# A change to a kernel

A Trainium2 kernel in raw Bass. Each change is traced through the code before it is run; then its result is given, and at the end why.

## The inputs

From the reference program:

~~~python
kernel_name = 'mk_sandwich_d2_jaxref_r8_3f8e07'
~~~

The reference program's inputs, by name, type and shape:

~~~text
L0_attn_x: float32 [1, 2048, 128]
L0_attn_w_qkv: float32 [384, 128]
L0_attn_w_proj: float32 [128, 128]
L0_attn_b_proj: float32 [128]
L0_ffn_gate_w: float32 [8, 128]
L0_ffn_expert_w: float32 [8, 128, 128]
L1_attn_Wq: float32 [128, 128]
L1_attn_bq: float32 [128]
L1_attn_Wk: float32 [128, 128]
L1_attn_bk: float32 [128]
L1_attn_Wv: float32 [128, 128]
L1_attn_bv: float32 [128]
L1_attn_Wo: float32 [128, 128]
L1_attn_bo: float32 [128]
L1_ffn_w_router: float32 [128, 8]
L1_ffn_w_gating: float32 [128, 8]
L1_ffn_w_gate: float32 [8, 128, 512]
L1_ffn_w_up: float32 [8, 128, 512]
L1_ffn_w_down: float32 [8, 512, 128]
~~~

## The kernel

This version passes the check below. Parts that the changes do not touch are left out, as marked.

~~~python
import concourse.bass as bass
from concourse import mybir
from contextlib import ExitStack
FP32 = mybir.dt.float32
BF16 = mybir.dt.bfloat16
ALU = mybir.AluOpType
ACT = mybir.ActivationFunctionType
AX = mybir.AxisListType
P = 128
N = 2048
NT = N // P
C = 512
NC = N // C
TC = C // P
H = 16
HD = P // H
SCALE = HD ** -0.5
NE = 8
# ... lines 19 to 23 left out
PARTS = 3
ROWS = PARTS * PARTS * HD
NAT_ROWS = 96
SHIFT_ROW = 96
T_ROWS = SHIFT_ROW + PARTS
class Chain:
    def __init__(self, sem):
        self.sem, self.n, self.turn, self.per, self.start = sem, 0, None, 0, 0
    def enter(self, turn, per):
        self.turn, self.per, self.start = turn, per, self.n
    def leave(self, turns):
        assert self.n - self.start == self.per, (self.n - self.start, self.per)
        self.n, self.turn = self.start + self.per * turns, None
    def value(self):
        return self.n if self.turn is None else self.turn * self.per + self.n
def sandwich(nc, x_in, w_qkv, w_proj, b_proj, gate_w, expert_w, Wq, bq, Wk, bk, Wv, bv, Wo, bo,
             w_router, w_gating, w_gate, w_up, w_down, out):
    ctx = ExitStack()
    with ctx:
        def sb(name, shape, dt=FP32):
            return ctx.enter_context(nc.sbuf_tensor(name, shape, dt))
        sems = {}
        def sem(name):
            if name not in sems:
                sems[name] = ctx.enter_context(nc.semaphore(name))
            return sems[name]
        X = sb("X", [P, NT, P])
        XN = sb("XN", [P, NT, P])
        XT = sb("XT", [P, N])
        ON = sb("ON", [P, NT, P])
        ident = sb("ident", [P, P])
        identb = sb("identb", [P, P], BF16)
        mask_nat = sb("mask_nat", [P, P], BF16)
        mask_t = sb("mask_t", [P, P], BF16)
        WT = sb("WT", [P, 16, P])
        gateT = sb("gateT", [P, NE])
        rgw = sb("rgw", [P, 2, NE])
        bias_bc = sb("bias_bc", [P, 3, P])
        bias_qk = sb("bias_qk", [P, 2])
        Wg = sb("Wg", [P, NE, F])
        Wu = sb("Wu", [P, NE, F])
# ... lines 65 to 82 stand in the diff
        expo = sb("expo", [P, NT, 2, NE])
        lred = sb("lred", [P, NT, 2])
        linv = sb("linv", [P, NT, 2])
        cw = sb("cw", [P, NT, NE])
        cwT = sb("cwT", [P, P])
        tie = sb("tie", [P, TC, NE])
        sc_max = sb("sc_max", [P, TC])
        sc_hit = sb("sc_hit", [P, TC, NE])
        onehot = sb("onehot", [P, TC, NE])
        A = sb("A", [P, 20480])
        V = A[:, 0:2048].rearrange("p (t h d) -> p t h d", t=NT, h=H)
        VH = [A[:, 2048 + 512 * s:2560 + 512 * s].rearrange("p (t d) -> p t d", t=NT)
              for s in range(2)]
        QS = [A[:, 8192 + 1024 * s:8192 + 1024 * (s + 1)].bitcast(BF16) for s in range(2)]
        KS = [A[:, 10240 + 1024 * s:10240 + 1024 * (s + 1)].bitcast(BF16) for s in range(2)]
        QP = A[:, 12288:15360].bitcast(BF16).rearrange("p (a n) -> p a n", a=PARTS)
        KP = A[:, 15360:18432].bitcast(BF16).rearrange("p (a n) -> p a n", a=PARTS)
        QF = [A[:, 18432 + C * i:18432 + C * (i + 1)] for i in range(2)]
        QR = [A[:, 19456 + C * i:19456 + C * (i + 1)] for i in range(2)]
# ... lines 102 to 105 left out
        HB = [A[:, 8192 + C * i:8192 + C * (i + 1)] for i in range(4)]
        SG = [A[:, 10240 + C * i:10240 + C * (i + 1)] for i in range(4)]
        XC = [A[:, 12288 + C * i:12288 + C * (i + 1)] for i in range(2)]
# ... lines 109 to 111 left out
        PS = ctx.enter_context(nc.psum_tensor("PS", [P, 8 * C], FP32))
        def bank(i, n=1):
            return PS[:, i * C:(i + n) * C]
        QD = [nc.dram_tensor(f"q_parts{l}", (PARTS, P, N), BF16, kind="Internal").ap() for l in range(2)]
        KD = [nc.dram_tensor(f"k_parts{l}", (PARTS, P, N), BF16, kind="Internal").ap() for l in range(2)]
        CD = nc.dram_tensor("cw_rows", (NE, N), FP32, kind="Internal").ap()
        link_sem = sem("dve_link")
        link_chain = Chain(link_sem)
        var_chain, std_chain = Chain(sem("var_ready")), Chain(sem("std_ready"))
        act_norms = [Chain(sem("var_ready")), Chain(sem("std_ready"))]
        def dve_link(dve, ins):
            link_chain.n += 1
            ins.then_inc(link_chain.sem, 1)
            dve.wait_ge(link_chain.sem, link_chain.value())
        def hold_wait():
            nc.vector.tensor_copy(held[:, 1:2], held[:, 0:1])
        def dve_norm(dve, src, ready=None):
            hold_wait()
            for t in range(TC):
                ins = nc.vector.bn_stats(stats[:, t, :], src(t))
            dve_link(dve, ins)
# ... lines 133 to 135 left out
            dve_link(dve, ins)
            var_chain.n += 1
            nc.vector.tensor_scalar(var_eps[:, :], mv[:, :, 1], LN_EPS, None, ALU.add).then_inc(var_chain.sem, 1)
            std_chain.n += 1
            dve.wait_ge(std_chain.sem, std_chain.value())
            dve_link(dve, nc.vector.reciprocal(rstd[:, :], std[:, :]))
        def dve_scale(dst, src, t):
            return nc.vector.tensor_scalar(dst, src, mv[:, t, 0:1], rstd[:, t:t + 1],
                                           ALU.subtract, ALU.mult)
        def act_std(act):
# ... lines 146 to 148 left out
            act.wait_ge(v.sem, v.value())
# ... lines 150 to 152 left out
        def chunk_of(buf, c):
            return buf[:, bass.ds(c * TC, TC), :]
        def cols(c, t=0, n=C):
            return bass.ds(c * C + t * P, n)
        def loop(eng, chains, per, turns=NC):
            class L:
                def __enter__(s):
                    s.f = eng.Fori(0, turns)
                    i = s.f.__enter__()
                    for ch, p in zip(chains, per):
                        ch.enter(i, p)
                    return i
                def __exit__(s, *a):
                    for ch in chains:
                        if a[0] is None:
# ... lines 168 to 179 stand in the diff
                    pieces = []
                    for k in range(k0, min(k0 + 2 * C, n), C):
                        w = min(C, n - k)
# ... lines 183 to 208 stand in the diff
            def steps(self, n):
                return self.g * (2 * STEPS[self.l]) + n
# ... lines 211 to 433 stand in the diff
                q = bass.AP(QD[l].tensor, head * (HD * N) + a * P * N, [[0, PARTS], [N, HD], [1, N]])
                k = bass.AP(KD[l].tensor, head * (HD * N), [[P * N, PARTS], [N, HD], [1, N]])
# ... lines 436 to 459 stand in the diff
                for t in range(TC):
                    ins = dve_scale(tile_of(XN, c, t), tile_of(X, c, t), t)
                ins.then_inc(sem(f"xn_ready{l}"), 1)
            with loop(dve, [link_chain], [6]) as c:
                for i, parts in ((0, QP), (1, KP)):
                    dve.wait_ge(sem(f"qk_biased{l}"), c * 2 + (i + 1))
                    p = [parts[:, a, cols(c)] for a in range(PARTS)]
                    dve_link(dve, nc.vector.tensor_copy(p[0], QF[i]))
                    dve_link(dve, nc.vector.tensor_tensor(QR[i], QF[i], p[0], ALU.subtract))
                    dve_link(dve, nc.vector.tensor_copy(p[1], QR[i]))
                    nc.vector.tensor_tensor(p[2], QR[i], p[1], ALU.subtract).then_inc(sem(f"parts_ready{l}"), 1)
                dve.wait_ge(sem(f"v_ready{l}"), c + 1)
                dst = V[:, bass.ds(c * TC, TC), :, 0:HD]
                src = bank(3).rearrange("p (t h d) -> p t h d", t=TC, h=H)
                if l == 0:
                    ins = nc.vector.tensor_copy(dst, src)
                else:
                    b = bias_bc[:, 1, :].rearrange("p (h d) -> p h d", h=H).unsqueeze(1).broadcast_to((P, TC, H, HD))
                    ins = nc.vector.tensor_tensor(dst, src, b, ALU.add)
                ins.then_inc(sem(f"v_taken{l}"), 1)
        def pe_transposes(src, b):
            for t in range(TC):
                ins = nc.tensor.transpose(PS[:, b * C + t * P:b * C + (t + 1) * P], src(t), ident[:, :])
            return ins
        def pe_front(pe, l):
            for c in range(NC):
# ... lines 486 to 489 left out
                for i, w in ((0, W_Q[l]), (1, W_K[l])):
                    pe.wait_ge(sem(f"qk_biased{l}"), c * 2)
                    nc.tensor.matmul(bank(1 + i), WT[:, w, :], XT[:, cols(c)], start=True, stop=True)\
                        .then_inc(sem(f"qk_ready{l}"), 1)
                pe.wait_ge(sem(f"v_taken{l}"), c)
                for t in range(TC):
                    ins = nc.tensor.matmul(PS[:, 3 * C + t * P:3 * C + (t + 1) * P], XT[:, cols(c, t, P)],
                                           WT[:, W_V[l], :], start=True, stop=True)
                ins.then_inc(sem(f"v_ready{l}"), 1)
        def act_front(act, l):
            with loop(act, act_norms, [1, 1]) as c:
                act_std(act)
            with act.Fori(0, NC) as c:
                act.wait_ge(sem(f"x_transposed{l}"), c + 1)
                nc.scalar.copy(XT[:, cols(c)], bank(0)).then_inc(sem(f"xt_ready{l}"), 1)
                for i in range(2):
                    act.wait_ge(sem(f"qk_ready{l}"), c * 2 + (i + 1))
                    act.wait_ge(sem(f"parts_ready{l}"), c * 2)
                    if l == 0:
                        ins = nc.scalar.copy(QF[i], bank(1 + i))
                    else:
                        ins = nc.scalar.activation(QF[i], bank(1 + i), ACT.Identity, bias=bias_qk[:, i:i + 1])
                    ins.then_inc(sem(f"qk_biased{l}"), 1)
        def sp_front(sp, l):
            with sp.Fori(0, NC) as c:
                for i, (parts, dst) in enumerate(((QP, QD[l]), (KP, KD[l]))):
                    sp.wait_ge(sem(f"parts_ready{l}"), c * 2 + (i + 1))
                    sp.dma_start(dst[:, :, cols(c)].rearrange("a p n -> p a n"), parts[:, :, cols(c)])\
                        .then_inc(sem(f"parts_stored{l}"), 16)
        def pe_project(pe, l):
            pe.wait_ge(asem(l, "o_used"), H * NC)
            for c in range(NC):
                pe.wait_ge(sem(f"ot_ready{l}"), c)
                pe_transposes(lambda t: tile_of(ON, c, t), 0).then_inc(sem(f"ot_transposed{l}"), 1)
                pe.wait_ge(sem(f"ot_ready{l}"), c + 1)
                pe.wait_ge(sem(f"y_taken{l}"), c)
                for t in range(TC):
                    ins = nc.tensor.matmul(PS[:, C + t * P:C + (t + 1) * P], XT[:, cols(c, t, P)],
                                           WT[:, W_O[l], :], start=True, stop=True)
                ins.then_inc(sem(f"y_ready{l}"), 1)
        def act_project(act, l):
            with loop(act, act_norms, [1, 1]) as c:
                act.wait_ge(sem(f"ot_transposed{l}"), c + 1)
                nc.scalar.copy(XT[:, cols(c)], bank(0)).then_inc(sem(f"ot_ready{l}"), 1)
                act_std(act)
        def dve_project(dve, l):
            bias = bias_bc[:, 0 if l == 0 else 2, :].unsqueeze(1).broadcast_to((P, TC, P))
            with loop(dve, [link_chain, var_chain, std_chain], [5, 1, 1]) as c:
                dve.wait_ge(sem(f"y_ready{l}"), c + 1)
                ins = nc.vector.tensor_tensor(chunk_of(XN, c), bank(1).rearrange("p (t n) -> p t n", t=TC), bias,
# ... lines 540 to 549 left out
        def dve_pick(dve):
# ... lines 551 to 555 left out
            with loop(dve, [link_chain, var_chain, std_chain], [4 + 2 * TC + 5, 1, 1]) as c:
# ... lines 557 to 567 left out
                for t in range(TC):
# ... lines 569 to 571 left out
                    nc.vector.tensor_tensor(picked, b, oh, ALU.mult).then_inc(sem("pick_taken"), 1)
# ... lines 573 to 599 left out
        def act_pick(act):
            with loop(act, act_norms, [1, 1]) as c:
                act_std(act)
            with loop(act, act_norms, [1, 1]) as c:
                act.wait_ge(sem("pick_transposed"), c + 1)
                nc.scalar.copy(XT[:, cols(c)], bank(0)).then_inc(sem("pick_xt"), 1)
                act_std(act)
        def dve_mix(dve):
# ... lines 608 to 617 left out
            nc.vector.tensor_tensor(logit[:, :, :, :], lg, bc(lred[:, :, :]), ALU.subtract).then_inc(sem("mix_shifted"), 1)
# ... lines 619 to 626 left out
            nc.vector.tensor_tensor(cw[:, :, :], cw[:, :, :], lred[:, :, 1].unsqueeze(2).broadcast_to((P, NT, NE)),
                                    ALU.mult).then_inc(sem("mix_cw"), 1)
# ... lines 629 to 636 left out
        def dve_mix_chunk(dve, cc, k):
            c = cc * 2 + k
            def weighted(e):
# ... lines 640 to 645 left out
                nc.vector.tensor_tensor(XC[e % 2], XT[:, cols(c)], CWB[k][:, e, :], ALU.mult).then_inc(sem("mix_xc"), 1)
            weighted(0)
            for i in range(32):
# ... lines 649 to 654 left out
                nc.vector.tensor_tensor(HB[i % 4], SG[i % 4], bank(4 + i % 2), ALU.mult).then_inc(sem("mix_h"), 1)
            dve.wait_ge(sem("mix_back"), c + 1)
            nc.vector.tensor_copy(chunk_of(XN, c), bank(0).rearrange("p (t n) -> p t n", t=TC)).then_inc(sem("mix_got"), 1)
# ... lines 658 to 662 left out
            nc.vector.tensor_tensor(chunk_of(X, c), chunk_of(X, c), chunk_of(XN, c), ALU.add).then_inc(sem("x_final"), 1)
        def act_mix(act):
            with loop(act, act_norms, [1, 1]) as c:
                act_std(act)
            with act.Fori(0, NC) as c:
                act.wait_ge(sem("mix_transposed"), c + 1)
                nc.scalar.copy(XT[:, cols(c)], bank(0)).then_inc(sem("mix_xt"), 1)
# ... lines 670 to 674 left out
            nc.scalar.copy(cwT[:, :], bank(0)[:, 0:P]).then_inc(sem("cw_rows"), 1)
            with loop(act, act_norms, [1, 1]) as c:
                for i in range(32):
# ... lines 678 to 680 left out
                    nc.scalar.activation(SG[i % 4], bank(2 + i % 2), ACT.Silu).then_inc(sem("mix_silu"), 1)
                act.wait_ge(sem("mix_down"), c * 32 + 32)
                nc.scalar.copy(o_sb[:, 0, :], bank(6)).then_inc(sem("mix_out"), 1)
                act_std(act)
        def pe_mix(pe):
            for c in range(NC):
# ... lines 687 to 690 left out
                for t in range(TC):
                    ins = nc.tensor.matmul(PS[:, bass.ds(c * (TC * 2 * NE) + (C + t * 2 * NE), 2 * NE)],
# ... lines 693 to 696 left out
            nc.tensor.transpose(bank(0)[:, 0:P], cw[:, :, :].rearrange("p t e -> p (t e)"), ident[:, :])\
                .then_inc(sem("cw_transposed"), 1)
            with pe.Fori(0, NC) as c:
                def down(i):
# ... lines 701 to 704 left out
                    nc.tensor.matmul(bank(6), Wd[:, i, :], HB[i % 4], start=i == 0, stop=i == 31)\
                        .then_inc(sem("mix_down"), 1)
                for i in range(32):
                    e, f = divmod(i, FB)
                    pe.wait_ge(sem("mix_silu"), c * 32 + (i - 1 if i >= 2 else 0))
                    nc.tensor.matmul(bank(2 + i % 2), Wg[:, e, f * P:(f + 1) * P], XT[:, cols(c)], start=True, stop=True)\
# ... lines 711 to 714 left out
                    nc.tensor.matmul(bank(4 + i % 2), Wu[:, e, f * P:(f + 1) * P], XC[e % 2], start=True, stop=True)\
# ... lines 716 to 722 left out
                pe_transposes(lambda t: o_sb[:, 0, t * P:(t + 1) * P], 0).then_inc(sem("mix_back"), 1)
        def sp_mix(sp):
            sp.wait_ge(sem("x_transposed1"), NC)
            sp.wait_ge(asem(1, "o_used"), H * NC)
            sp.dma_start(Wd[:, :, :], w_down.rearrange("e (f p) h -> p (e f) h", p=P)).then_inc(sem("wd_loaded"), 16)
            sp.wait_ge(sem("cw_rows"), 1)
            for t in range(NT):
                sp.dma_start(CD[:, t * P:(t + 1) * P], cwT[t * NE:(t + 1) * NE, :]).then_inc(sem("cw_stored"), 16)
            sp.wait_ge(sem("cw_stored"), NT * 16)
            out_v = out[0].rearrange("(t p) d -> p t d", p=P)
            def load(c):
                if c >= 2:
                    sp.wait_ge(sem("mix_xc"), 1 + (c - 1) * NE)
                src = bass.AP(CD.tensor, c * C, [[0, P], [N, NE], [1, C]])
                sp.dma_start(CWB[c % 2], src).then_inc(sem(f"cw_loaded{c % 2}"), 16)
            load(0)
            load(1)
            for c in range(NC):
# ... lines 741 to 743 left out
                sp.dma_start(out_v[:, c * TC:(c + 1) * TC, :], chunk_of(X, c)).then_inc(sem("stored"), 16)
# ... lines 745 to 748 left out
        def _(sp):
            sp.dma_start(X[:, :, :], x_in[0].rearrange("(t p) d -> p t d", p=P)).then_inc(sem("x_loaded"), 16)
# ... lines 751 to 755 left out
            for i, b in enumerate((b_proj, bv, bo)):
                sp.dma_start(bias_bc[:, i, :], b.partition_broadcast(P)).then_inc(sem("b_loaded"), 16)
            for i, b in enumerate((bq, bk)):
                sp.dma_start(bias_qk[:, i:i + 1], b.rearrange("(p a) -> p a", a=1)).then_inc(sem("b_loaded"), 16)
            for i, w in enumerate((w_router, w_gating)):
                sp.dma_start(rgw[:, i, :], w).then_inc(sem("b_loaded"), 16)
            sp.dma_start(Wg[:, :, :], w_gate.rearrange("e h f -> h e f")).then_inc(sem("wgu_loaded"), 16)
            sp.dma_start(Wu[:, :, :], w_up.rearrange("e h f -> h e f")).then_inc(sem("wgu_loaded"), 16)
            sp_front(sp, 0)
            sp_attention(sp, 0)
            sp_front(sp, 1)
            sp_attention(sp, 1)
            sp_mix(sp)
        @block.gpsimd
        def _(pool):
            nc.gpsimd.memset(ident[:, :], 0.0).then_inc(sem("zeroed"), 1)
# ... lines 772 to 778 stand in the diff
            nc.gpsimd.affine_select(out=mask_nat[:, :], in_=mask_nat[:, :], compare_op=ALU.is_ge, fill=MASKED, base=0,
                                    pattern=[[-1, P]], channel_multiplier=1).then_inc(sem("consts"), 1)
            nc.gpsimd.affine_select(out=mask_t[:, :], in_=mask_t[:, :], compare_op=ALU.is_ge, fill=MASKED, base=0,
                                    pattern=[[1, P]], channel_multiplier=-1).then_inc(sem("consts"), 1)
            for e in range(NE):
                nc.gpsimd.memset(tie[:, :, e], float(NE - e)).then_inc(sem("consts"), 1)
            for s in range(2):
                nc.gpsimd.memset(VH[s], 0.0).then_inc(sem("v_zeroed"), 1)
                pool.wait_ge(sem("v_zeroed"), s + 1)
                nc.gpsimd.memset(VH[s][:, :, HD], 1.0).then_inc(sem("pads"), 1)
                nc.gpsimd.memset(QS[s], 0.0).then_inc(sem("pads"), 1)
                nc.gpsimd.memset(KS[s], 0.0).then_inc(sem("ks_zeroed"), 1)
                pool.wait_ge(sem("ks_zeroed"), s + 1)
                nc.gpsimd.memset(KS[s][SHIFT_ROW:P, :], 1.0).then_inc(sem("ks_ones"), 1)
                pool.wait_ge(sem("ks_ones"), s + 1)
            nc.gpsimd.memset(probs_diag[:, :, :], 0.0).then_inc(sem("pads"), 1)
# ... lines 795 to 798 left out
        def _(act):
            for b in range(4):
                act.wait_ge(sem("w_transposed"), b + 1)
                nc.scalar.copy(WT[:, 4 * b:4 * b + 4, :].rearrange("p b c -> p (b c)"), bank(b + 1))\
                    .then_inc(sem("w_ready"), 1)
            act.wait_ge(sem("w_transposed"), 5)
            nc.scalar.copy(gateT[:, :], bank(5)[:, 0:NE]).then_inc(sem("w_ready"), 1)
# ... lines 806 to 808 left out
            act_attention(act, 0)
# ... lines 810 to 812 left out
            act_attention(act, 1)
# ... lines 814 to 816 left out
        def _(dve):
# ... lines 818 to 832 left out
        def _(pe):
            pe.wait_ge(sem("consts"), CONSTS)
            pe.wait_ge(sem("w_loaded"), 8 * 16)
            for b in range(4):
                for i in range(4):
                    ins = nc.tensor.transpose(PS[:, (b + 1) * C + i * P:(b + 1) * C + (i + 1) * P], raw[:, 4 * b + i, :],
                                              ident[:, :])
                ins.then_inc(sem("w_transposed"), 1)
            nc.tensor.transpose(bank(5)[:, 0:NE], raw_gate, ident[0:NE, 0:NE]).then_inc(sem("w_transposed"), 1)
# ... lines 842 to 856 left out
def kernel(**inputs):
# ... lines 858 to 862 left out
    for name in INS:
        a = np.ascontiguousarray(inputs[name])
        arrays[f"in_{name}"] = a
        args.append(nc.dram_tensor(f"in_{name}", a.shape, mybir.dt.from_np(a.dtype), kind="ExternalInput").ap())
# ... lines 867 to 870 left out
~~~

## The check

Each version is built for the chip and then run in the instruction-level simulator with its race detector on. The run must end, and the outputs must be finite and agree with the reference within bounds. A version can fail by a data race, a semaphore race, a deadlock, NaN or inf, wrong values, a read of memory that it has not written, or a refusal by the build. The simulator fills memory that was never written with NaN and refuses most reads of bytes that still belong to an earlier tile.

## Change 1, to the kernel above

~~~diff
--- before.py
+++ after.py
@@ -65,18 +65,18 @@
         probs = sb("probs", [P, 4, C])
         probs_diag = sb("probs_diag", [P, TC, C])
         o_sb = sb("o_sb", [P, 2, C])
-        max_row = sb("max_row", [P, 2, P], BF16)
+        max_row = sb("max_row", [P, 4, P], BF16)
         stats = sb("stats", [P, TC, 6])
         held = sb("held", [P, 2])
         mv = sb("mv", [P, TC, 2])
         var_eps = sb("var_eps", [P, TC])
         std = sb("std", [P, TC])
         rstd = sb("rstd", [P, TC])
-        mx = sb("mx", [P, 2, TC, 2])
-        neg_max = sb("neg_max", [P, TC])
+        mx = sb("mx", [P, 4, TC, 2])
+        zeros = sb("zeros", [P, TC])
+        neg_max = sb("neg_max", [P, 4, TC])
         rest1 = sb("rest1", [P, TC])
-        rest2 = sb("rest2", [P, TC])
-        max_parts = sb("max_parts", [P, 2, PARTS, TC], BF16)
+        max_parts = sb("max_parts", [P, 4, PARTS, TC], BF16)
         osum = sb("osum", [P, TC, HD + 1])
         oinv = sb("oinv", [P, TC])
         logit = sb("logit", [P, NT, 2, NE])
@@ -168,12 +168,18 @@
                             ch.leave(turns)
                     return s.f.__exit__(*a)
             return L()
-        def key_tiles(l, c):
-            return NT if l == 0 else TC * (c + 1)
-        ORDER = [[0, 1, 2, 3], [0, 3, 1, 2]]
-        LEAD = 2
-        def max_items(l, c):
-            items = []
+        ORDER = [[0, 1, 2, 3], [3, 2, 1, 0]]
+        LEAD = 3
+        TURN = 2 * NC
+        OPERANDS = 2 * PARTS * 16
+        def chunk(l, j):
+            return ORDER[l][j % NC]
+        def key_tiles(l, j):
+            return NT if l == 0 else TC * (chunk(l, j) + 1)
+        def steps_before(l, j):
+            return sum(key_tiles(l, u) for u in range(j))
+        def max_items(l, j):
+            items, c = [], chunk(l, j)
             for t in range(TC):
                 n = N if l == 0 else (TC * c + t + 1) * P
                 for s, k0 in enumerate(range(0, n, 2 * C)):
@@ -183,26 +189,24 @@
                         pieces.append((k, w, l == 1 and k + w == n))
                     items.append((t, s, pieces))
             return items
-        SLOTS = [[2, 2, 2, 2], [1, 1, 2, 2]]
-        STEPS = [sum(key_tiles(l, c) for c in range(NC)) for l in range(2)]
-        ITEMS = [sum(len(max_items(l, c)) for c in range(NC)) for l in range(2)]
-        def units(l, pair_first, pair_last):
-            order, res, step = ORDER[l], [], 0
-            item0 = [0]
-            for j in range(2 * NC + LEAD):
-                item0.append(item0[-1] + len(max_items(l, order[j % NC])))
-            for j in range(2 * NC):
-                c = order[j % NC]
-                v = j + LEAD
-                ahead = None if pair_last and v >= 2 * NC else (v // NC, order[v % NC], item0[v])
-                res.append((j, j // NC, c, step, ahead))
-                step += key_tiles(l, c)
-            return res
-        def o_pos(l, c, nitems):
-            at = 3
-            return at, sum(1 for k in range(nitems) if k * key_tiles(l, c) // max(nitems, 1) < at)
-        def m_pos(l, c):
-            return 8 if key_tiles(l, c) > 8 else key_tiles(l, c)
+        def items_before(l, j):
+            return sum(len(max_items(l, u)) for u in range(j))
+        def slots(l, j):
+            return 2 if l == 0 or chunk(l, j) >= 2 else 1
+        def ahead(l, j, last):
+            return [] if last and j + LEAD >= TURN else max_items(l, j + LEAD)
+        def items_at(l, j, n, i):
+            return [r for r in range(n) if r * key_tiles(l, j) // n == i]
+        def out_step(l, j):
+            return 3 if key_tiles(l, j) == TC else 5
+        def row_events(l, j, last):
+            ev = [[[(10, 2)]] * NC, [[(6, 1), (11, 2)], [(8, 2)], [(6, 2)], []]][l][j % NC]
+            return [(at, j + d) for at, d in ev if not (last and j + d >= TURN)]
+        def row_bank(l, v):
+            return 6 + (v % 2 if l == 1 and v % NC == 1 else (v + 1) % 2)
+        ROWS_AHEAD = [2, 1]
+        STEPS = [steps_before(l, NC) for l in range(2)]
+        ITEMS = [items_before(l, NC) for l in range(2)]
         class Turn:
             def __init__(self, l, g):
                 self.l, self.g = l, g
@@ -211,223 +215,230 @@
             def items(self, n):
                 return self.g * (2 * ITEMS[self.l]) + n
             def units(self, n):
-                return self.g * (2 * NC) + n
+                return self.g * TURN + n
+            def halves(self, n):
+                return self.g * (TURN // 2 * 16) + 16 * n
             def heads(self, n):
                 return self.g * 2 + n
-        def pairs(eng, l, body):
+        def turns(eng, l, body, chain=None, per=0):
             body(Turn(l, 0), True, False)
             with eng.Fori(1, H // 2 - 1) as g:
+                if chain:
+                    chain.n -= per
+                    chain.enter(g, per)
                 body(Turn(l, g), False, False)
+            if chain:
+                chain.leave(H // 2 - 1)
             body(Turn(l, H // 2 - 1), False, True)
         def asem(l, name):
             return sem(f"{name}{l}")
-        def pe_max_item(pe, l, T, s, c, r, item):
-            t, _, pieces = item
+        def slot(j):
+            return j // NC % 2
+        def pe_max_item(pe, l, T, v, r):
+            c = chunk(l, v)
+            t, _, pieces = max_items(l, v)[r]
+            r += items_before(l, v)
             if not (isinstance(T.g, int) and T.g == 0 and r < 2):
                 pe.wait_ge(asem(l, "max_taken"), T.items(r - 1))
             at = (r % 2) * 2
-            q = QS[s % 2][0:NAT_ROWS, c * C + t * P:c * C + (t + 1) * P]
+            q = QS[slot(v)][0:NAT_ROWS, c * C + t * P:c * C + (t + 1) * P]
             for n, (k, w, diag) in enumerate(pieces):
                 dst = PS[:, (at + n) * C:(at + n) * C + w]
-                ins = nc.tensor.matmul(dst, q, KS[s % 2][0:NAT_ROWS, k:k + w], start=True, stop=not diag)
+                ins = nc.tensor.matmul(dst, q, KS[slot(v)][0:NAT_ROWS, k:k + w], start=True, stop=not diag)
                 if diag:
                     ins = nc.tensor.matmul(dst[:, w - P:w], identb[:, :], mask_nat[:, :], start=False, stop=True)
             ins.then_inc(asem(l, "max_scores"), 1)
-        def pe_max_transpose(pe, l, T, v):
+        def row_psum(l, v):
+            return PS[0:PARTS * TC, row_bank(l, v) * C:row_bank(l, v) * C + P // 2].bitcast(BF16)
+        def pe_max_rows(pe, l, T, v):
             pe.wait_ge(asem(l, "max_parts_ready"), T.units(v + 1))
-            dst = PS[0:PARTS * TC, (6 + v % 2) * C:(6 + v % 2) * C + P // 2].bitcast(BF16)
-            nc.tensor.transpose(dst, max_parts[:, v % 2, :, :].rearrange("p a t -> p (a t)"),
+            nc.tensor.transpose(row_psum(l, v), max_parts[:, v % 4, :, :].rearrange("p a t -> p (a t)"),
                                 identb[:, :]).then_inc(asem(l, "max_rows"), 1)
+        def pe_transpose_out(pe, l, T, j):
+            pe.wait_ge(asem(l, "o_copied"), T.units(j + 1))
+            b = (6 + j % 2) * C
+            for t in range(TC):
+                ins = nc.tensor.transpose(PS[:, b + t * P:b + (t + 1) * P], o_sb[:, j % 2, t * P:(t + 1) * P],
+                                          ident[:, :])
+            ins.then_inc(asem(l, "o_transposed"), 1)
         def pe_attention(pe, l):
             pe.wait_ge(sem(f"v_taken{l}"), NC)
             pe.wait_ge(asem(l, "operands"), OPERANDS)
             T0 = Turn(l, 0)
-            r = 0
             for v in range(LEAD):
-                for item in max_items(l, ORDER[l][v]):
-                    pe_max_item(pe, l, T0, 0, ORDER[l][v], r, item)
-                    r += 1
-                if v == 0:
-                    pe_max_transpose(pe, l, T0, 0)
+                for r in range(len(max_items(l, v))):
+                    pe_max_item(pe, l, T0, v, r)
+                if v >= 1 and v - 1 < ROWS_AHEAD[l]:
+                    pe_max_rows(pe, l, T0, v - 1)
+            def weigh(j, i):
+                nk, c = key_tiles(l, j), chunk(l, j)
+                diag = l == 1 and i >= nk - TC
+                g = i % TC
+                q0 = P * g if diag and c > 0 else 0
+                src = probs_diag[:, g, q0:C] if diag else probs[:, (steps_before(l, j % TURN) + i) % 4, :]
+                b = (6 + j % 2) * C
+                nc.tensor.matmul(PS[32 * g:32 * g + 32, b + q0:b + C], VH[slot(j)][:, i, :], src,
+                                 start=i < TC, stop=i >= nk - TC, skip_group_check=True)\
+                    .then_inc(asem(l, "weighed"), 1)
             def body(T, first, last):
-                for j, s, c, step0, ahead in units(l, first, last):
-                    nk = key_tiles(l, c)
-                    items = max_items(l, ahead[1]) if ahead else []
-                    opos, _ = o_pos(l, c, len(items))
-                    mpos = m_pos(l, c)
-                    has_o = not (first and j == 0)
-                    has_m = not (last and j == 2 * NC - 1)
-                    ob = (6 + j % 2) * C
-                    r = 0
-                    def scores(i):
-                        n = step0 + i
+                behind = [] if first else [(TURN - 1, key_tiles(l, TURN - 1) - 2), (TURN - 1, key_tiles(l, TURN - 1) - 1)]
+                for j in range(TURN):
+                    nk, c, n0 = key_tiles(l, j), chunk(l, j), steps_before(l, j)
+                    items = ahead(l, j, last)
+                    rows = row_events(l, j, last)
+                    for i in range(nk):
+                        n = n0 + i
+                        if i == out_step(l, j) and not (first and j == 0):
+                            pe_transpose_out(pe, l, T, j - 1)
+                        for k, (at, v) in enumerate(rows):
+                            if i == at:
+                                if k:
+                                    pe.wait_ge(asem(l, "max_row_copied"), T.units(v))
+                                elif not (first and j == 0):
+                                    pe.wait_ge(asem(l, "o_used"), T.units(j))
+                                pe_max_rows(pe, l, T, v)
+                        if i == 0:
+                            pe.wait_ge(asem(l, f"max_shift{j % 2}_"), T.halves(j // 2 + 1))
                         if not (first and n < 2):
                             pe.wait_ge(asem(l, "exp_done"), T.steps(n - 1))
-                        if i == 0:
-                            pe.wait_ge(asem(l, "max_shift"), T.units(j + 1) * 48)
-                        q0 = P * (i - (nk - TC)) if l == 1 and i >= nk - TC else 0
+                        diag = l == 1 and i >= nk - TC
+                        q0 = P * (i % TC) if diag else 0
                         dst = PS[:, (4 + n % 2) * C + q0:(5 + n % 2) * C]
-                        diag = l == 1 and i >= nk - TC
-                        ins = nc.tensor.matmul(dst, KS[s][0:T_ROWS, i * P:(i + 1) * P],
-                                               QS[s][0:T_ROWS, c * C + q0:(c + 1) * C], start=True, stop=not diag)
+                        ins = nc.tensor.matmul(dst, KS[slot(j)][0:T_ROWS, i * P:(i + 1) * P],
+                                               QS[slot(j)][0:T_ROWS, c * C + q0:(c + 1) * C], start=True, stop=not diag)
                         if diag:
                             ins = nc.tensor.matmul(dst[:, 0:P], identb[:, :], mask_t[:, :], start=False, stop=True)
                         ins.then_inc(asem(l, "scores_t"), 1)
-                    def weigh(i):
-                        n = step0 + i
-                        pe.wait_ge(asem(l, "exp_done"), T.steps(n + 1))
-                        if i == 0 and not (first and j < 2):
-                            pe.wait_ge(asem(l, "o_used"), T.units(j - 1))
+                        for r in items_at(l, j, len(items), i) if items else []:
+                            if r == 0 and j % NC == NC - LEAD:
+                                pe.wait_ge(asem(l, "operands"), T.heads(slot(j) + 2) * OPERANDS)
+                            pe_max_item(pe, l, T, j + LEAD, r)
+                        if i == 2:
+                            if j % NC == 0:
+                                pe.wait_ge(asem(l, "values"), T.heads(slot(j) + 1))
+                            if not (first and j < 2):
+                                pe.wait_ge(asem(l, "o_used"), T.units(j - 1))
+                        behind.append((j, i))
+                        if n >= 2 or not first:
+                            weigh(*behind.pop(0))
+                if last:
+                    pe.wait_ge(asem(l, "exp_done"), H * STEPS[l])
+                    for u in behind:
+                        weigh(*u)
+            turns(pe, l, body)
+            pe_transpose_out(pe, l, Turn(l, H // 2 - 1), TURN - 1)
+        def act_out_copy(act, l, T, j):
+            act.wait_ge(asem(l, "weighed"), T.steps(steps_before(l, j + 1)))
+            nc.scalar.copy(o_sb[:, j % 2, :], bank(6 + j % 2)).then_inc(asem(l, "o_copied"), 1)
+        def act_max_rows(act, l, T, v):
+            act.wait_ge(asem(l, "max_rows"), T.units(v + 1))
+            nc.scalar.copy(max_row[0:PARTS * TC, v % 4, :], row_psum(l, v)).then_inc(asem(l, "max_row_copied"), 1)
+        def act_attention(act, l):
+            for v in range(ROWS_AHEAD[l]):
+                act_max_rows(act, l, Turn(l, 0), v)
+            def body(T, first, last):
+                for j in range(TURN):
+                    nk, n0 = key_tiles(l, j), steps_before(l, j)
+                    for i in range(nk):
+                        n = n0 + i
+                        if i == 3 and not (first and j == 0):
+                            act_out_copy(act, l, T, j - 1)
+                        for at, v in row_events(l, j, last):
+                            if i == at:
+                                act_max_rows(act, l, T, v)
+                        act.wait_ge(asem(l, "scores_t"), T.steps(n + 1))
                         diag = l == 1 and i >= nk - TC
-                        q0 = P * (i % TC) if diag and c > 0 else 0
-                        src = probs_diag[:, i % TC, q0:C] if diag else probs[:, n % 4, :]
-                        g = i % TC
-                        nc.tensor.matmul(PS[32 * g:32 * g + 32, ob + q0:ob + C], VH[s][:, i, :], src,
-                                         start=i < TC, stop=i >= nk - TC,
-                                         skip_group_check=True).then_inc(asem(l, "weighed"), 1)
-                    if j % NC == 0:
-                        pe.wait_ge(asem(l, "values"), T.heads(s + 1))
-                    if j % NC == NC - LEAD and ahead:
-                        pe.wait_ge(asem(l, "operands"), T.heads(s + 2) * OPERANDS)
-                    for i in range(nk + 2):
-                        if i == opos and has_o:
-                            pe.wait_ge(asem(l, "o_copied"), T.units(j))
-                            for t in range(TC):
-                                ins = nc.tensor.transpose(
-                                    PS[:, (6 + (j + 1) % 2) * C + t * P:(6 + (j + 1) % 2) * C + (t + 1) * P],
-                                    o_sb[:, (j + 1) % 2, t * P:(t + 1) * P], ident[:, :])
-                            ins.then_inc(asem(l, "o_transposed"), 1)
-                        if i == mpos and has_m:
-                            if has_o:
-                                pe.wait_ge(asem(l, "o_used"), T.units(j))
-                            pe_max_transpose(pe, l, T, j + 1)
-                        if i < nk:
-                            scores(i)
-                            while r < len(items) and r * nk // len(items) <= i:
-                                pe_max_item(pe, l, T, ahead[0], ahead[1], ahead[2] + r, items[r])
-                                r += 1
-                        if i >= 2:
-                            weigh(i - 2)
-            pairs(pe, l, body)
-            pe.wait_ge(asem(l, "o_copied"), H * NC)
-            for t in range(TC):
-                ins = nc.tensor.transpose(PS[:, 7 * C + t * P:7 * C + (t + 1) * P],
-                                          o_sb[:, 1, t * P:(t + 1) * P], ident[:, :])
-            ins.then_inc(asem(l, "o_transposed"), 1)
-        def act_o_copy(act, l, T, j):
-            n = sum(key_tiles(l, ORDER[l][u % NC]) for u in range(j + 1)) if j >= 0 else 0
-            act.wait_ge(asem(l, "weighed"), T.steps(n))
-            if not (isinstance(T.g, int) and T.g == 0 and j < 2):
-                act.wait_ge(asem(l, "o_used"), T.units(j - 1))
-            nc.scalar.copy(o_sb[:, j % 2, :], bank(6 + j % 2)).then_inc(asem(l, "o_copied"), 1)
-        def act_max_copy(act, l, T, v):
-            act.wait_ge(asem(l, "max_rows"), T.units(v + 1))
-            if not (isinstance(T.g, int) and T.g == 0 and v < 2):
-                act.wait_ge(asem(l, "max_shift"), T.units(v - 1) * 48)
-            src = PS[0:PARTS * TC, (6 + v % 2) * C:(6 + v % 2) * C + P // 2].bitcast(BF16)
-            nc.scalar.copy(max_row[0:PARTS * TC, v % 2, :], src).then_inc(asem(l, "max_row_copied"), 1)
-        def act_attention(act, l):
-            act_max_copy(act, l, Turn(l, 0), 0)
-            def body(T, first, last):
-                for j, s, c, step0, ahead in units(l, first, last):
-                    nk = key_tiles(l, c)
-                    for i in range(nk):
-                        n = step0 + i
-                        if i == 2 and not (first and j == 0):
-                            act_o_copy(act, l, T, j - 1)
-                        if i == m_pos(l, c) and not (last and j == 2 * NC - 1):
-                            act_max_copy(act, l, T, j + 1)
-                        diag = l == 1 and i >= nk - TC
-                        act.wait_ge(asem(l, "scores_t"), T.steps(n + 1))
-                        if diag:
-                            if not (first and j == 0):
-                                act.wait_ge(asem(l, "weighed"), T.steps(step0))
-                        elif not (first and n < 4):
-                            act.wait_ge(asem(l, "weighed"), T.steps(n - 3))
                         q0 = P * (i % TC) if diag else 0
                         dst = probs_diag[:, i % TC, q0:C] if diag else probs[:, n % 4, :]
                         nc.scalar.activation(dst, PS[:, (4 + n % 2) * C + q0:(5 + n % 2) * C], ACT.Exp,
                                              scale=SCALE).then_inc(asem(l, "exp_done"), 1)
-                    if nk == m_pos(l, c) and not (last and j == 2 * NC - 1):
-                        act_max_copy(act, l, T, j + 1)
-            pairs(act, l, body)
-            act_o_copy(act, l, Turn(l, H // 2 - 1), 2 * NC - 1)
-        def dve_max_chain(dve, l, T, v):
-            c = ORDER[l][v % NC]
-            dve_link(dve, nc.vector.tensor_reduce(neg_max[:, :], mx[:, v % 2, :, 0:SLOTS[l][c]], AX.X, ALU.max,
-                                                  negate=True))
-            if not (isinstance(T.g, int) and T.g == 0 and v < 2):
-                dve.wait_ge(asem(l, "max_rows"), T.units(v - 1))
-            m = max_parts[:, v % 2]
-            dve_link(dve, nc.vector.tensor_copy(m[:, 0, :], neg_max[:, :]))
-            dve_link(dve, nc.vector.tensor_tensor(rest1[:, :], neg_max[:, :], m[:, 0, :], ALU.subtract))
-            dve_link(dve, nc.vector.tensor_copy(m[:, 1, :], rest1[:, :]))
-            nc.vector.tensor_tensor(m[:, 2, :], rest1[:, :], m[:, 1, :], ALU.subtract)\
-                .then_inc(asem(l, "max_parts_ready"), 1)
-        MAX_LINKS = 4
-        def dve_reduce(dve, l, T, v, r, item):
-            t, slot, pieces = item
+            turns(act, l, body)
+            act_out_copy(act, l, Turn(l, H // 2 - 1), TURN - 1)
+        def dve_reduce(dve, l, T, v, r):
+            t, s, pieces = max_items(l, v)[r]
+            r += items_before(l, v)
             w = pieces[-1][0] + pieces[-1][1] - pieces[0][0]
             dve.wait_ge(asem(l, "max_scores"), T.items(r + 1))
             at = (r % 2) * 2 * C
-            return nc.vector.tensor_reduce(mx[:, v % 2, t, slot:slot + 1], PS[:, at:at + w], AX.X, ALU.max)\
+            nc.vector.tensor_reduce(mx[:, v % 4, t, s:s + 1], PS[:, at:at + w], AX.X, ALU.max)\
                 .then_inc(asem(l, "max_taken"), 1)
-        def dve_output(dve, l, T, j, s, c):
-            dve.wait_ge(asem(l, "o_transposed"), T.units(j + 1))
-            if not (isinstance(T.g, int) and T.g == 0 and j == 0):
-                dve.wait_ge(asem(l, "o_used"), T.units(j))
-            src = bank(6 + j % 2).rearrange("p (t g d) -> p t d g", t=TC, g=4)
-            dve_link(dve, nc.vector.tensor_reduce(osum[:, :, :], src[:, :, 0:HD + 1, :], AX.X, ALU.add))
-            dve_link(dve, nc.vector.reciprocal(oinv[:, :], osum[:, :, HD]))
-            dst = ON[:, c * TC:(c + 1) * TC, bass.ds(T.heads(s) * HD, HD)]
-            nc.vector.tensor_tensor(dst, osum[:, :, 0:HD], oinv[:, :].unsqueeze(2).broadcast_to((P, TC, HD)),
-                                    ALU.mult).then_inc(asem(l, "o_used"), 1)
-        OUT_LINKS = 2
+        def dve_neg_max(dve, l, T, v):
+            dve.wait_ge(asem(l, "max_taken"), T.items(items_before(l, v + 1)))
+            nc.vector.tensor_reduce(neg_max[:, v % 4, :], mx[:, v % 4, :, 0:slots(l, v)], AX.X, ALU.max,
+                                    negate=True).then_inc(asem(l, "max_known"), 1)
+        def dve_output(dve, l, T, j):
+            def total():
+                dve.wait_ge(asem(l, "o_transposed"), T.units(j + 1))
+                src = bank(6 + j % 2).rearrange("p (t g d) -> p t d g", t=TC, g=4)
+                nc.vector.tensor_reduce(osum[:, :, :], src[:, :, 0:HD + 1, :], AX.X, ALU.add)\
+                    .then_inc(asem(l, "o_summed"), 1)
+            def inverse():
+                dve.wait_ge(asem(l, "o_summed"), T.units(j + 1))
+                nc.vector.reciprocal(oinv[:, :], osum[:, :, HD]).then_inc(asem(l, "o_inverse"), 1)
+            def divide():
+                dve.wait_ge(asem(l, "o_inverse"), T.units(j + 1))
+                c = chunk(l, j)
+                dst = ON[:, c * TC:(c + 1) * TC, bass.ds(T.heads(slot(j) if j >= 0 else -1) * HD, HD)]
+                nc.vector.tensor_tensor(dst, osum[:, :, 0:HD], oinv[:, :].unsqueeze(2).broadcast_to((P, TC, HD)),
+                                        ALU.mult).then_inc(asem(l, "o_used"), 1)
+            return [total, inverse, divide]
         def dve_attention(dve, l):
             T0 = Turn(l, 0)
-            r = 0
             for v in range(LEAD):
-                for item in max_items(l, ORDER[l][v]):
-                    dve_reduce(dve, l, T0, v, r, item)
-                    r += 1
-                dve.wait_ge(asem(l, "max_taken"), r)
-                dve_max_chain(dve, l, T0, v)
+                for r in range(len(max_items(l, v))):
+                    dve_reduce(dve, l, T0, v, r)
+                    if r == 0 and v >= 1:
+                        dve_neg_max(dve, l, T0, v - 1)
             def body(T, first, last):
-                for j, s, c, step0, ahead in units(l, first, last):
-                    items = max_items(l, ahead[1]) if ahead else []
-                    _, before = o_pos(l, c, len(items))
-                    pj = j - 1
-                    for n in range(len(items) + 1):
-                        if n == before and not (first and j == 0):
-                            dve_output(dve, l, T, pj, pj // NC if pj >= 0 else -1, ORDER[l][pj % NC])
-                        if n < len(items):
-                            dve_reduce(dve, l, T, j + LEAD, ahead[2] + n, items[n])
-                    if ahead:
-                        dve.wait_ge(asem(l, "max_taken"), T.items(ahead[2] + len(items)))
-                        dve_max_chain(dve, l, T, j + LEAD)
-            per = 2 * NC * (MAX_LINKS + OUT_LINKS)
-            body(Turn(l, 0), True, False)
-            turns = H // 2 - 2
-            with dve.Fori(1, H // 2 - 1) as g:
-                base = link_chain.n
-                link_chain.n -= per
-                link_chain.enter(g, per)
-                body(Turn(l, g), False, False)
-            link_chain.leave(turns + 1)
-            assert link_chain.n == base + per * turns
-            body(Turn(l, H // 2 - 1), False, True)
-            dve_output(dve, l, Turn(l, H // 2 - 1), 2 * NC - 1, 1, ORDER[l][NC - 1])
+                for j in range(TURN):
+                    items = ahead(l, j, last)
+                    before = sum(len(items_at(l, j, len(items), i)) for i in range(out_step(l, j))) if items else 0
+                    out_ops = [] if first and j == 0 else dve_output(dve, l, T, j - 1)
+                    for r in range(len(items)):
+                        if r >= before and out_ops:
+                            out_ops.pop(0)()
+                        dve_reduce(dve, l, T, j + LEAD, r)
+                        if r == 0:
+                            dve_neg_max(dve, l, T, j + LEAD - 1)
+                    if not items and j + LEAD == TURN:
+                        dve_neg_max(dve, l, T, TURN - 1)
+                    for op in out_ops:
+                        op()
+            turns(dve, l, body)
+            dve.wait_ge(asem(l, "o_used"), H * NC - 1)
+            for op in dve_output(dve, l, Turn(l, H // 2 - 1), TURN - 1):
+                op()
+        pool_chain = Chain(sem("pool_link"))
+        def pool_link(pool, ins):
+            pool_chain.n += 1
+            ins.then_inc(pool_chain.sem, 1)
+            pool.wait_ge(pool_chain.sem, pool_chain.value())
+        def pool_max_parts(pool, l, T, v):
+            tt = nc.gpsimd.tensor_tensor
+            m, x = max_parts[:, v % 4], neg_max[:, v % 4, :]
+            pool.wait_ge(asem(l, "max_known"), T.units(v + 1))
+            pool_link(pool, tt(m[:, 0, :], x, zeros[:, :], ALU.add))
+            pool_link(pool, tt(rest1[:, :], x, m[:, 0, :], ALU.subtract))
+            pool_link(pool, tt(m[:, 1, :], rest1[:, :], zeros[:, :], ALU.add))
+            tt(m[:, 2, :], rest1[:, :], m[:, 1, :], ALU.subtract).then_inc(asem(l, "max_parts_ready"), 1)
+        PART_LINKS = 3
         def pool_attention(pool, l):
             pool.wait_ge(sem(f"v_taken{l}"), NC)
-            def values(T, s, free):
-                if free:
-                    pool.wait_ge(asem(l, "weighed"), T.steps((s - 1) * STEPS[l]))
-                nc.gpsimd.tensor_copy(VH[s % 2][:, :, 0:HD], V[:, :, T.heads(s), :]).then_inc(asem(l, "values"), 1)
+            def values(T, head):
+                nc.gpsimd.tensor_copy(VH[head % 2][:, :, 0:HD], V[:, :, T.heads(head), :]).then_inc(asem(l, "values"), 1)
+            T0 = Turn(l, 0)
+            values(T0, 0)
+            for v in range(LEAD):
+                pool_max_parts(pool, l, T0, v)
             def body(T, first, last):
-                for s in range(2):
-                    values(T, s, not first)
-            pairs(pool, l, body)
-        OPERANDS = 2 * PARTS * 16
+                for j in range(TURN):
+                    if j % NC == 1 and not (last and slot(j) == 1):
+                        if not (first and slot(j) == 0):
+                            pool.wait_ge(asem(l, "weighed"), T.steps(slot(j) * STEPS[l]))
+                        values(T, slot(j) + 1)
+                    if ahead(l, j, last):
+                        pool_max_parts(pool, l, T, j + LEAD)
+            turns(pool, l, body, pool_chain, TURN * PART_LINKS)
         def sp_operands(sp, l, head, s):
             for a in range(PARTS):
                 rows = slice(a * PARTS * HD, (a + 1) * PARTS * HD)
@@ -436,24 +447,24 @@
                 sp.dma_start(QS[s][rows, :], q).then_inc(asem(l, "operands"), 16)
                 sp.dma_start(KS[s][rows, :], k).then_inc(asem(l, "operands"), 16)
         def sp_max_rows(sp, l, T, v):
-            c, s = ORDER[l][v % NC], (v // NC) % 2
+            c = chunk(l, v)
             sp.wait_ge(asem(l, "max_row_copied"), T.units(v + 1))
-            for a in range(PARTS):
-                dst = QS[s][SHIFT_ROW + a:SHIFT_ROW + a + 1, c * C:(c + 1) * C].rearrange("p (t n) -> p t n", t=TC)
-                sp.dma_start(dst, max_row[a * TC:(a + 1) * TC, v % 2, :]).then_inc(asem(l, "max_shift"), 16)
+            dst = QS[slot(v)][SHIFT_ROW:SHIFT_ROW + PARTS, c * C:(c + 1) * C].rearrange("p (t n) -> p t n", t=TC)
+            sp.dma_start(dst, max_row[0:PARTS * TC, v % 4, :]).then_inc(asem(l, f"max_shift{v % 2}_"), 16)
         def sp_attention(sp, l):
             sp.wait_ge(sem(f"parts_stored{l}"), 2 * NC * 16)
             sp_operands(sp, l, 0, 0)
-            sp_max_rows(sp, l, Turn(l, 0), 0)
+            for v in range(ROWS_AHEAD[l]):
+                sp_max_rows(sp, l, Turn(l, 0), v)
             def body(T, first, last):
-                for j, s, c, step0, ahead in units(l, first, last):
-                    if j % NC == 0 and not (last and s == 1):
-                        if not (first and s == 0):
-                            sp.wait_ge(asem(l, "weighed"), T.steps(s * STEPS[l]))
-                        sp_operands(sp, l, T.heads(s + 1), (s + 1) % 2)
-                    if not (last and j == 2 * NC - 1):
-                        sp_max_rows(sp, l, T, j + 1)
-            pairs(sp, l, body)
+                for j in range(TURN):
+                    if j % NC == 0 and not (last and slot(j) == 1):
+                        if not (first and slot(j) == 0):
+                            sp.wait_ge(asem(l, "weighed"), T.steps(slot(j) * STEPS[l]))
+                        sp_operands(sp, l, T.heads(slot(j) + 1), (slot(j) + 1) % 2)
+                    for _, v in row_events(l, j, last):
+                        sp_max_rows(sp, l, T, v)
+            turns(sp, l, body)
         def dve_front(dve, l):
             with loop(dve, [link_chain, var_chain, std_chain], [3, 1, 1]) as c:
                 dve_norm(dve, lambda t: tile_of(X, c, t))
@@ -772,7 +783,8 @@
             nc.gpsimd.memset(identb[:, :], 0.0).then_inc(sem("zeroed"), 1)
             nc.gpsimd.memset(mask_nat[:, :], 0.0).then_inc(sem("zeroed"), 1)
             nc.gpsimd.memset(mask_t[:, :], 0.0).then_inc(sem("zeroed"), 1)
-            pool.wait_ge(sem("zeroed"), 4)
+            nc.gpsimd.memset(zeros[:, :], 0.0).then_inc(sem("zeroed"), 1)
+            pool.wait_ge(sem("zeroed"), 5)
             for m in (ident, identb):
                 nc.gpsimd.affine_select(out=m[:, :], in_=m[:, :], compare_op=ALU.not_equal, fill=1.0, base=0,
                                         pattern=[[-1, P]], channel_multiplier=1).then_inc(sem("consts"), 1)
~~~

### Trace

1. The diff in order:
 - Tiles: `max_row`, `mx`, `neg_max`, `max_parts` go to four slots (`v % 4`). `zeros` is added and `rest2` dropped.
 - Schedule helpers: `ORDER[1]` becomes `[3, 2, 1, 0]` and `LEAD` becomes 3. `items_at`, `out_step`, `row_events` and `row_bank` are new.
 - `pairs` becomes `turns`, which can carry a chain.
 - PE: rows go to bank 6 or 7 by `row_bank`, the `behind` list delays weighing by two steps, and `max_shift{parity}_` semaphores are used.
 - ACT: the waits on `weighed`, `o_used` and `max_shift` go away.
 - DVE: `dve_output` becomes three operations spread between reductions, and `dve_neg_max` is separate.
 - Pool: it takes over `pool_max_parts` with `pool_chain`.
 - SP: one DMA carries all three shift rows.
 - Constants: a fifth `zeroed` memset.

2. Tiles and `zeros`. The growth is a few KiB at most per partition. `zeros` is written by Pool with `then_inc(sem("zeroed"), 1)`, and the wait goes from 4 to 5, with five memsets in the hunk. Pool reads `zeros` later on the same queue, behind that wait. `pool_max_parts` touches only SBUF tiles, so the ban on Pool touching PSUM, stated on the Trainium skill's PSUM page, is respected.

3. Pool chain. Three lead units give 9 links and the first body gives 24, so `n = 33`. Inside the loop `n` becomes 9 and `start = 9`, and at g=1 the first value is 24 + 10 = 34, which continues correctly. `leave(7)` checks 33 - 9 = 24 and sets 9 + 168 = 177, which is 9 plus seven bodies. The counts agree.

4. Does ACT overwrite `probs[:, n % 4, :]` before it is weighed? PE at step n issues scores n, then weighs n-2. So `scores_t` = n+1 comes after weigh n-3, and slot n%4 was last read by weigh n-4. The Trainium skill's TensorE page says matmuls complete in program order, so the removed wait is covered. `probs_diag` for chunk 0 follows chunk 1's last four steps, again four steps back. This closes.

5. Could two DMAs be in flight on one `max_shift` semaphore? For layer 0, DMA v is issued after ACT copies row v at step 10 of unit v-2. PE waited for DMA v-2 at step 0 of that unit, so the two do not overlap. Layer 1 emits v=1 and v=2 in unit 0, v=3 in unit 1 and v=4 in unit 2, each after its same-parity predecessor was waited for. `max_row[v % 4]` is rewritten after unit v-4's wait as well. The single DMA has shape [3,4,128] against [12,128]; both hold 1536 elements in order a, t, n. The old code already paired [1,4,128] with [4,128]. What the builder makes of the new pair is not printed.

6. Row banks. Layer 0, unit j: `row_bank(0, j+2)` = 6 + (j+1)%2, the bank that unit j-1's output occupied, so PE waits for `o_used` at `T.units(j)`. Layer 1: v%4 = 1, 2, 0 use bank 7 from even units, and v%4 = 3 uses bank 6 from an odd unit. No row lands on the accumulator of the running unit. The cost is that PE blocks on DVE's `divide` at the row step.

7. Can PE block at a row step while DVE waits for a PE item that comes later? DVE runs, per item, `if r >= before and out_ops: out_ops.pop(0)()` and then `dve_reduce(...)`, which waits `max_scores` for `T.items(r + 1)`. So `total` precedes reduce `before`, `inverse` precedes reduce `before+1`, and `divide` (which increments `o_used`) precedes reduce `before+2`. Hence items `before` and `before+1` must be issued by PE before its row wait.
 - Layer 0: 8 items and 16 tiles, so item r is at step 2r. `out_step` is 5, items 0, 1, 2 lie earlier, and `before = 3`. Items 3 and 4 are at steps 6 and 8, and the row event is at 10. This closes for layer 0.

8. Layer 1, first body.
 - j=0: the row at step 6 has no `o_used` wait because of `not (first and j == 0)`, and `out_ops` is empty. It runs.
 - j=1: chunk 2, 12 tiles. `ahead` is v=4, chunk 3, 8 items at steps 0, 1, 3, 4, 6, 7, 9, 10. `before = 4`. Items 4 and 5 are at steps 6 and 7, and the row is at 8, so it runs.
 - j=2: chunk 1, 8 tiles. `ahead` is v=5, chunk 2; for t=0..3 the key count is 1152 to 1536, two slots each, so 8 items, item r at step r. `out_step` is 5, so `before = 5`. The row event is `(6, 2)`, v=4.

9. Run j=2 by hand. At step 5 PE issues the transposes for unit 1, scores 5 and item 5. At step 6 the row block comes first: k is 0 and j is not 0, so `pe.wait_ge(asem(l, "o_used"), T.units(j))` waits for 2. Only unit 0 has been divided, so `o_used` is 1. DVE at r=5 runs `total`, then reduces item 5. At r=6 it runs `inverse`, then reduce 6 waits for `max_scores` of item 6. PE issues item 6 at step 6 after the row block, behind its own wait. `divide` for unit 1 stands at r=7, behind reduce 6 on DVE. PE waits for DVE and DVE waits for PE. `o_used` is incremented only in `divide`, and `max_scores` only in `pe_max_item`, so no other engine breaks the cycle.

10. The other unit of the same kind. At j=4 (16 tiles) the lead is v=7, chunk 0, 4 items at steps 0, 4, 8, 12. `before = 2`, and the row is at 6. DVE runs `total` at r=2 and then waits for item 2 at step 8, while PE stands at step 6. This would also stick.

11. Remaining places. `values` waits for `weighed`, which finishes at step 1 of the next unit, and is needed at step 2. The operand wait at j%4 = 1 asks for `T.heads(slot(j) + 2)` heads, already issued by SP at j%4 = 0. `max_parts` and `neg_max` reuse after four units lies behind later PE scores. None of these fails earlier.

12. Weighing: layer 0 should run through. Layer 1 should stop in its first body at unit 2, on every schedule, because both waits stand in program order on in-order queues. The only rival is an unseen builder objection to the DMA shape, which no line supports. The forecast is a hang.

Verdict before the run: it deadlocks (chance of passing: 4 in 100).

### Result

The version deadlocked.

~~~text
DeadlockException: Deadlock detected!
simulate(): machine quiescent with 41 timeline(s) still parked — deadlock:
  core 0 I-2489: parked on SemWait { wait: SyncWait { sync_type: semaphore, id: 163, ant_name: Some("max_rows1"), wait_mode: sem_ge_imm, wait_value: Some(5), wait_reg: None }, receive_overhead_ns: 8 }
  core 0 I-306: parked on SemWait { wait: SyncWait { sync_type: semaphore, id: 118, ant_name: Some("max_row_copied1"), wait_mode: sem_ge_imm, wait_value: Some(5), wait_reg: None }, receive_overhead_ns: 0 }
  core 0 I-4934: parked on SemWait { wait: SyncWait { sync_type: semaphore, id: 197, ant_name: Some("max_scores1"), wait_mode: sem_ge_imm, wait_value: Some(39), wait_reg: None }, receive_overhead_ns: 7 }
[cut]
~~~

## Trying a fix

Steps 9 and 10 found it: `max_rows1` >= 5 and `max_row_copied1` >= 5 await row 4; `max_scores1` >= 39 awaits item 6 of v=5 (24 + 8 + 6 + 1). The repair runs all output operations before reduction `before`; j=0 of later turns and j=6 share the slip.

~~~diff
--- before.py
+++ after.py
@@ -396,5 +396,5 @@
                     out_ops = [] if first and j == 0 else dve_output(dve, l, T, j - 1)
                     for r in range(len(items)):
-                        if r >= before and out_ops:
+                        while r >= before and out_ops:
                             out_ops.pop(0)()
                         dve_reduce(dve, l, T, j + LEAD, r)
~~~

`total` now needs only transposes that PE issues at `out_step`, and every item below `before` is already issued there. `inverse` and `divide` follow without another item, so `o_used` rises before each row step needs it. Semaphore totals, tiles and operation order within an output stay the same. The remaining risk is a race or a second stall in layer 1, which the hang stopped in its first body; the printed waits show none. Chance of passing: 84 in 100.

The patched version passed the check.

The run confirms that both layers now finish and that the check finds no race or second stall behind the hang; the patched version was not run on a chip. The patch cures the fault. It gives up the spreading of `total`, `inverse` and `divide` between reductions in every unit that had it, also in layer 0 and at layer 1's j=1, where steps 7 and 8 show no cycle. A condition on the units at risk would keep it there.

## Why change 1 failed

The deciding rule comes from the code: on two in-order queues, each wait precedes in program order the increment that the other one needs. Before the change, `dve_output` ran whole at `n == before`, so no reduction of a later item stood between its operations. A chip would hang too; the Trainium skill's page on debugging hangs names unsatisfiable semaphore waits as a cause.

The trace in hindsight. Step 9 decided it, and its cause is the real one. The messages show the wait for item 6 and two waits for row 4; PE's own wait for `o_used1` is not among the printed lines and follows from the code.

Step 1 is false in "ACT: the waits on `weighed`, `o_used` and `max_shift` go away": `act_out_copy` keeps `act.wait_ge(asem(l, "weighed"), ...)`. Step 2 is false in "with five memsets in the hunk": the hunk shows four, and the fifth, on `ident`, is the line printed just before it; the wait for 5 is still right. Step 11 is misleading in "is needed at step 2": values copied in unit 1 are first needed at step 2 of unit 4.

Step 10's second place, j=4, recounts correctly (items at 0, 4, 8, 12, row at 6), but "The other unit of the same kind" is too narrow. From the second turn on, j=0 has the same item and row steps as j=4, and j=6 in every turn but the last repeats j=2. The failing run stopped before all of them; the patched version ran through them.

Step 5 left open the builder's view of the [3,4,128] DMA. The result settles it, since the program was built and simulated.

To carry over. When work on one in-order engine is spread between operations that wait for another in-order engine, list for every unit what the other engine issues before each of its own waits, and check that the increment it waits for is not placed behind a wait for something it issues only after that wait.
